# A change to a kernel

A Trainium2 kernel in raw Bass. Each change is traced through the code before it is run; then its result is given, and at the end why.

## The inputs

From the reference program:

~~~python
kernel_name = 'mk_macaron_d1_jaxref_r8_a5b7fc'
~~~

The reference program's inputs, by name, type and shape:

~~~text
L0_attn_x: float32 [1, 1024, 256]
L0_attn_Wq: float32 [256, 256]
L0_attn_Wk: float32 [256, 256]
L0_attn_Wv: float32 [256, 256]
L0_attn_Wo: float32 [256, 256]
L0_attn_norm_w: float32 [256]
L0_ffn_gate_w: float32 [16, 256]
L0_ffn_sgate_w: float32 [1, 256]
L0_ffn_w13: float32 [16, 352, 256]
L0_ffn_w2: float32 [16, 256, 176]
L0_ffn_shared_gate_up_w: float32 [1408, 256]
L0_ffn_shared_down_w: float32 [256, 704]
~~~

## The kernel

This version passes the check below. Parts that the changes do not touch are left out, as marked.

~~~python
from contextlib import ExitStack
import numpy as np
import concourse.bass as bass
from concourse import mybir
F32 = mybir.dt.float32
I32 = mybir.dt.int32
ALU = mybir.AluOpType
ACT = mybir.ActivationFunctionType
AX = mybir.AxisListType
P = 128
N = 1024
D = 256
KD = D // P
NT = N // P
HALF = 512
NE, TOPK = 16, 4
FE, FS = 176, 704
KE = FE // 2
NC = NE + 1
CH = 64
NH = 2
LN_EPS, RMS_EPS = 1e-5, 1e-6
TL = (TOPK * N + NE * (P - 1)) // P
SLOTS = TL * P
R_CF, R_ID, ROW = D, D + NE, D + NE + 4
NA = 2
NX, NY = 3, 4
NJ = 6
LAST = FS - (NJ - 1) * P
UNITS = 2 * NJ
C_ID, C_TRI, C_LE, C_SE, C_ST, C_SLOT, C_TILE = 0, 128, 384, 512, 640, 768, 768 + TL
C_ALL = C_TILE + TL
I_TOK, I_DUMP = 0, NT
I_ALL = NT + TL
def spread(a, axis, n):
    a = a.unsqueeze(axis)
    shape = list(a.shape)
    shape[axis] = n
    return a.broadcast_to(shape)
def macaron(nc, x, w13, w2, wsh1, wsh2, wgate, wkqv, woT, normw, consts, iconsts, out):
    ctx = ExitStack()
    def sb(name, shape, dt=F32):
        return ctx.enter_context(nc.sbuf_tensor(name, shape, dt))
    def sem(name):
        return ctx.enter_context(nc.semaphore(name))
    with ctx:
        ps = ctx.enter_context(nc.psum_tensor("ps", [P, 8, HALF], F32))
        slots_dram = nc.dram_tensor("slots", [SLOTS, ROW], F32, kind="Internal").ap()
        sums_dram = [[nc.dram_tensor(f"sums{f}_{a}", [N + P, D], F32, kind="Internal").ap() for a in range(NA)]
# ... lines 50 to 52 left out
        X = sb("X", [P, NT, D])
        XR = sb("XR", [P, NT, ROW])
        XT = sb("XT", [P, KD, N])
# ... lines 56 to 59 left out
        WG = sb("WG", [P, KD, NC])
        WA = sb("WA", [P, KD, 3 * D])
        WO = sb("WO", [P, NH, D])
# ... lines 63 to 66 left out
        ones = sb("ones", [P, P])
        zeros = sb("zeros", [P, ROW])
        warm = sb("warm", [P, HALF], mybir.dt.bfloat16)
        st6 = sb("st6", [P, NT, 6])
# ... lines 71 to 98 left out
        def area(at, n):
            return ar[:, at:at + n]
# ... lines 101 to 111 left out
        A = area(0, 2 * N).rearrange("p (h n) -> p h n", h=NH)
        K = area(2 * N, 2 * N).rearrange("p (h n) -> p h n", h=NH)
        Q = area(4 * N, 2 * N).rearrange("p (h n) -> p h n", h=NH)
        E1 = sb("E1", [P, NH, N])
        V = back
# ... lines 117 to 120 left out
        U = [xs_all[:, i * D:(i + 1) * D].rearrange("p (h n) -> p h n", h=NH) for i in range(2)]
        ST = [sb(f"ST{i}", [P, NH, P]) for i in range(3)]
# ... lines 123 to 125 left out
        G = sb("G", [P, NH, NT])
        SM = [sb(f"SM{p}", [P, NH * P]) for p in range(3)]
        OT = [sb(f"OT{p}", [P, NH, P]) for p in range(4)]
# ... lines 129 to 140 left out
        s_x = [sem(f"s_x{q}") for q in range(4)]
        s_cst, s_wg, s_ws, s_we, s_wa, s_fill, s_zero, s_zero2, s_out = (
            sem(n) for n in "s_cst s_wg s_ws s_we s_wa s_fill s_zero s_zero2 s_out".split())
        s_set, s_ids = sem("s_set"), sem("s_ids")
        s_mv, s_ln, s_rs, s_xn, s_tp, s_xc = (sem(n) for n in "s_mv s_ln s_rs s_xn s_tp s_xc".split())
        s_lg, s_lgc, s_ex, s_sgx, s_sel, s_rank, s_pos, s_disp, s_tab, s_chain = (
            sem(n) for n in "s_lg s_lgc s_ex s_sgx s_sel s_rank s_pos s_disp s_tab s_chain".split())
# ... lines 148 to 153 left out
        s_tmp, s_xu = sem("s_tmp"), sem("s_xu")
        a_kp, a_qp, a_sk, a_s2, a_sq, a_q, a_wo = (sem("a_" + n) for n in "kp qp sk s2 sq q wo".split())
        a_steps, a_L, a_K, a_A, a_e = (sem("a_" + n) for n in "steps L K A e".split())
        a_vp, a_v, a_kg, a_qk, a_c, a_kt, a_sc, a_kv, a_sm, a_u, a_st, a_o, a_ow = (
# ... lines 158 to 160 left out
        def wait(eng, s, v):
            if v > 0:
                eng.wait_ge(s, v)
        def half(h):
            return slice(h * HALF, (h + 1) * HALF)
        def tok(t):
            return slice(t * P, (t + 1) * P)
        def quarter(q):
            return slice(q * D, (q + 1) * D)
        def t_bank(c, t):
            return (t % 2, 6 + t % 2, 3)[c]
        B_KT, B_SC, B_KV, B_Y = 4, 5, 6, 7
        def rates_to(c, t):
            return NT // 2 * c + (t // 2 + 1 if c < 2 else t + 1)
        def ups(f, u):
            return (NJ - 1) * (2 * f + u // NJ) + min(u % NJ + 1, NJ - 1)
        def turns_of(a):
            return len(range(a, TL, NA))
        @block.sync
        def _(sp):
            for q in range(4):
                sp.dma_start(X[:, 2 * q:2 * q + 2, :], x[:, 2 * q:2 * q + 2, :]).then_inc(s_x[q], 16)
            sp.dma_start(cst[:, :], consts).then_inc(s_cst, 16)
            sp.dma_start(ics[:, :], iconsts).then_inc(s_cst, 16)
            sp.dma_start(WG[:, :, :], wgate).then_inc(s_wg, 16)
            sp.dma_start(WS1[:, :, :, :], wsh1).then_inc(s_ws, 16)
            sp.dma_start(WS2[:, :, :], wsh2).then_inc(s_ws, 16)
            sp.wait_ge(s_set, 1)
            sp.dma_start(slots_dram.rearrange("(t p) n -> p t n", p=P), spread(zeros[:, :], 1, TL)).then_inc(s_fill, 16)
            for e in range(0, NE, 4):
                sp.dma_start(W13[:, e:e + 4, :, :], w13[:, e:e + 4, :, :]).then_inc(s_we, 16)
            sp.dma_start(W2[:, :, :, :], w2).then_inc(s_we, 16)
            for a in range(NA):
                sp.dma_start(sums_dram[0][a][:, :].rearrange("(t p) n -> p t n", p=P),
                             spread(zeros[:, 0:D], 1, NT + 1)).then_inc(s_zero, 16)
            def meanwhile(i):
                if i < KD:
                    sp.dma_start(WA[:, i, :], wkqv[:, i, :]).then_inc(s_wa, 16)
                elif i == KD:
                    sp.dma_start(WO[:, :, :], woT).then_inc(s_wa, 16)
                elif i == KD + 1:
                    sp.dma_start(nw[:, :], normw).then_inc(s_wa, 16)
                elif i < KD + 2 + NA * (NT + 1):
                    a, t = divmod(i - KD - 2, NT + 1)
                    sp.dma_start(sums_dram[1][a][tok(t), :], zeros[:, 0:D]).then_inc(s_zero2, 16)
            for f in range(2):
                sp.wait_ge(s_disp, 16 * NT * TOPK * (f + 1))
                for i in range(TL):
                    wait(sp, s_hm, TL * f + i - NX + 1)
                    sp.dma_start(xs[i % NX], slots_dram[tok(i), :]).then_inc(s_xs[i % NX], 16)
                    if f == 0 and i >= NX:
                        meanwhile(i - NX)
                for a in range(NA):
                    sp.wait_ge(s_sum[a], 16 * turns_of(a) * (f + 1))
                for q in range(NT // 2):
                    wait(sp, s_xu, NT * 2 * f + 2 * q - 2 if q >= 2 else 0)
                    for a in range(NA):
                        rows = sums_dram[f][a][2 * q * P:(2 * q + 2) * P, :].rearrange("(t p) n -> p t n", p=P)
                        sp.dma_start(acb[q % 2][:, a, :, :], rows).then_inc(s_acb[q % 2], 16)
            for t in range(NT):
                sp.wait_ge(s_xu, 2 * NT + t + 1)
                sp.dma_start(out[tok(t), :], X[:, t, :]).then_inc(s_out, 16)
            sp.wait_ge(s_out, 16 * NT)
        @block.tensor
        def _(pe):
            def keep_warm(n, bank):
                for _ in range(n):
                    pe.matmul(ps[:, bank, :], warm[:, 0:P], warm[:, :], start=True, stop=True)
            def turned(c, t):
                pe.wait_ge(s_xn, NT * c + t + 1)
                wait(pe, s_xc, NT * c + t - (1 if c < 2 else 0))
                for k in range(KD):
                    mm = pe.transpose(ps[:, t_bank(c, t), k * P:(k + 1) * P], XR[:, t, k * P:(k + 1) * P], ident)
                mm.then_inc(s_tp, 1)
            def logits(f, t):
                pe.wait_ge(s_xc, NT * 2 * f + t + 1)
                for k in range(KD):
                    mm = pe.matmul(ps[:, 2, t * NC:(t + 1) * NC], XT[:, k, tok(t)], WG[:, k, :], start=k == 0, stop=k == KD - 1)
                if t == NT - 1:
                    mm.then_inc(s_lg, 1)
            def ranks(f):
                pe.wait_ge(s_sel, f + 1)
                pe.matmul(ps[:, 3, 0:NT * NE], ones[:, :], upto[:, :, :].rearrange("p e t -> p t e"), start=True, stop=False)
                pe.matmul(ps[:, 3, 0:NT * NE], minus_later, gt[:, :, :].rearrange("p t e -> p (t e)"), start=False, stop=True)
                pe.matmul(ps[:, 3, NT * NE:NT * NE + NE], ones[:, :], upto[:, :, NT - 1], start=True, stop=True).then_inc(s_rank, 1)
            def unit_in(f, u):
# ... lines 247 to 251 left out
                for k in range(KD):
                    mm = pe.matmul(ps[:, 4 + u % 2, :], WS1[:, k, 2 * (NJ - 1) if last else j, :], XT[:, k, half(h)],
                                   start=k == 0, stop=k == KD - 1)
                mm.then_inc(s_ug, 1)
                if not last:
                    for k in range(KD):
                        mm = pe.matmul(ps[:, 6 + u % 2, :], WS1[:, k, NJ - 1 + j, :], XT[:, k, half(h)],
                                       start=k == 0, stop=k == KD - 1)
                    mm.then_inc(s_uu, 1)
            def unit_out(f, u):
                h, j = u // NJ, u % NJ
                if j == 0:
                    if h == 0:
                        pe.wait_ge(s_xc, NT * (2 * f + 1))
                    else:
                        pe.wait_ge(s_pos, f + 1)
                pe.wait_ge(s_uh, UNITS * f + u + 1)
                rows = slice(0, LAST if j == NJ - 1 else P)
                for i in range(4):
                    mm = pe.matmul(ps[:, 2 * h + i // 2, i % 2 * D:(i % 2 + 1) * D], Hs[u % 2][rows, tok(i)], WS2[rows, j, :],
                                   start=j == 0 and i % 2 == 0, stop=j == NJ - 1, skip_group_check=True)
                mm.then_inc(s_u2, 1)
            def slot_turn(f, i):
                pe.wait_ge(s_xs[i % NX], 16 * (len(range(i % NX, TL, NX)) * f + i // NX + 1))
                if i < 2:
                    pe.wait_ge(s_xsh, NT * f + NT // 2)
                wait(pe, s_xtc, TL * f + i - 1)
                for k in range(KD):
                    mm = pe.transpose(ps[:, i % 2, k * P:(k + 1) * P], xs[i % NX][:, k * P:(k + 1) * P], ident)
                mm.then_inc(s_tx, 1)
            def slot_in(f, i, e):
                if i == 0:
                    pe.wait_ge(s_we, 80)
                pe.wait_ge(s_xtc, TL * f + i + 1)
                if i < 2:
                    pe.wait_ge(s_uh, UNITS * (f + 1))
                else:
                    pe.wait_ge(s_hm, TL * f + i - 1)
                for k in range(KD):
                    w = W13[:, bass.ds(e, 1), k, :].rearrange("p a n -> p (a n)")
                    mm = pe.matmul(ps[:, 4 + i % 2, 0:2 * FE], xt[i % 2][:, k * P:(k + 1) * P], w, start=k == 0, stop=k == KD - 1)
                mm.then_inc(s_l1, 1)
            def slot_hidden(f, i):
                pe.wait_ge(s_hm, TL * f + i + 1)
                wait(pe, s_htc, TL * f + i - 1)
                for c in range(2):
                    mm = pe.transpose(ps[0:KE, 6 + i % 2, c * P:(c + 1) * P], hm[i % 2][:, c * KE:(c + 1) * KE], ident)
                mm.then_inc(s_ht, 1)
            def slot_out(f, i, e):
                if i < 2:
                    pe.wait_ge(s_xsh, NT * (f + 1))
                wait(pe, s_y, TL * f + i - 1)
                pe.wait_ge(s_htc, TL * f + i + 1)
                for c in range(2):
                    w = W2[:, bass.ds(e, 1), c, :].rearrange("p a n -> p (a n)")
                    mm = pe.matmul(ps[:, 2 + i % 2, 0:D], ht[i % 2][:, c * P:(c + 1) * P], w, start=c == 0, stop=c == 1)
                mm.then_inc(s_l2, 1)
            def expert(i):
                return nc.values_load(tab[0:1, i:i + 1], engines=[mybir.EngineType.PE], min_val=0, max_val=NE - 1,
                                      skip_runtime_bounds_check_because="a count of tiles, held at the last expert's number")
            def ffn(f):
                if f == 0:
                    pe.wait_ge(s_cst, 32)
                    pe.wait_ge(s_wg, 16)
                    for t in range(NT + 1):
                        if t < NT:
                            turned(0, t)
                        if t > 0:
                            logits(0, t - 1)
                unit_in(f, 0)
                unit_in(f, 1)
                ranks(f)
                unit_out(f, 0)
                for u in range(2, UNITS):
                    unit_in(f, u)
                    unit_out(f, u - 1)
                unit_out(f, UNITS - 1)
                pe.wait_ge(s_tab, f + 1)
                slot_turn(f, 0)
                e = [None] * TL
                e[0] = expert(0)
                for i in range(TL + 1):
                    if i > 0:
                        slot_hidden(f, i - 1)
                    if i < TL:
                        slot_in(f, i, e[i])
                    if i + 1 < TL:
                        slot_turn(f, i + 1)
                    if i > 0:
                        slot_out(f, i - 1, e[i - 1])
                    if i + 1 < TL:
                        e[i + 1] = expert(i + 1)
            def attention():
                pe.wait_ge(s_wa, 64)
                for t in range(NT):
                    turned(1, t)
                def project(h, e, cols, bank, done):
                    for k in range(KD):
                        mm = pe.matmul(ps[:, bank + 2 * h + e, :], WA[:, k, cols + e * P:cols + (e + 1) * P], XT[:, k, half(h)],
                                       start=k == 0, stop=k == KD - 1)
                    mm.then_inc(done, 1)
                for cols, bank, done in ((0, 0, a_kp), (D, 4, a_qp)):
                    for h in range(2):
                        pe.wait_ge(s_xc, NT + (4 * h + 4 if cols == 0 else NT))
                        for e in range(NH):
                            project(h, e, cols, bank, done)
                for t in range(NT):
                    pe.wait_ge(a_sk, t // 2 + 1)
                    for k in range(KD):
                        mm = pe.matmul(ps[:, t // 2, t % 2 * D:(t % 2 + 1) * D], XT[:, k, tok(t)], WA[:, k, 2 * D:3 * D],
                                       start=k == 0, stop=k == KD - 1)
                    if t % 2 == 1:
                        mm.then_inc(a_vp, 1)
                pe.wait_ge(a_q, 4)
                keep_warm(8, B_KT)
                def turn_k(t):
                    pe.wait_ge(a_kg, t + 1)
                    wait(pe, a_kt, t)
                    for h in range(NH):
                        mm = pe.transpose(ps[:, B_KT, h * P:(h + 1) * P], Kg[t % 2][:, h, :], ident)
                    mm.then_inc(a_c, 1)
                def scores(t):
                    pe.wait_ge(a_qk, t + 1)
                    wait(pe, a_sm, t)
                    for h in range(NH):
                        mm = pe.matmul(ps[:, B_SC, h * P:(h + 1) * P], Kg[t % 2][:, h, :], Qd[t % 4][:, h, :], start=True, stop=True)
                    mm.then_inc(a_sc, 1)
                def kv(t):
                    pe.wait_ge(a_kt, t + 1)
                    pe.wait_ge(a_v, t // 2 + 1)
                    wait(pe, a_u, t)
                    for h in range(NH):
                        mm = pe.matmul(ps[:, B_KV, h * P:(h + 1) * P], Kt[t % 2][:, h * P:(h + 1) * P], V[:, t, h * P:(h + 1) * P],
                                       start=True, stop=True)
                    mm.then_inc(a_kv, 1)
                def outputs(t):
                    pe.wait_ge(a_sm, t + 1)
                    wait(pe, a_ow, t - 1)
                    pe.wait_ge(a_v, max(t // 2, t % 2) + 1)
                    wait(pe, a_st, t)
                    for h in range(NH):
                        to = ps[:, t % 2, h * P:(h + 1) * P]
                        mm = pe.matmul(to, V[:, t, h * P:(h + 1) * P], SM[t % 3][:, h * P:(h + 1) * P], start=True, stop=t == 0)
                        if t > 0:
                            mm = pe.matmul(to, ST[t % 3][:, h, :], Qd[t % 4][:, h, :], start=False, stop=True)
                    mm.then_inc(a_o, 1)
                def product(t):
                    if t == 0:
                        pe.wait_ge(a_wo, 1)
                    pe.wait_ge(a_ow, t + 1)
                    wait(pe, s_xu, NT + t if t > 0 else 0)
                    for k in range(NH):
                        pe.matmul(ps[:, B_Y, 0:D], OT[t % 4][:, k, :], WO[:, k, :], start=k == 0, stop=k == NH - 1)
                    pe.wait_ge(f_sq, t + 1)
                    for k in range(NH):
                        mm = pe.matmul(ps[:, B_Y, D:D + 1], Os[t % 2][:, k, :], ones[:, 0:1], start=k == 0, stop=k == NH - 1)
                    mm.then_inc(f_y, 1)
                for i in range(NT + 6):
# ... lines 410 to 420 left out
                        pe.wait_ge(a_v, NT // 2)
                    if 5 <= i < NT + 5:
                        turned(2, i - 5)
                    if i >= 6:
                        logits(1, i - 6)
            pe.wait_ge(s_set, 1)
            keep_warm(6, 3)
            ffn(0)
            attention()
            ffn(1)
        @block.scalar
        def _(act):
            chain = [0]
            def rates(c, t, n):
                some = slice(t, t + n)
                act.wait_ge(s_mv, NT * c + t + n)
                act.activation(lnv[:, some], mv[:, some, 1], ACT.Ln, bias=eps_ln[:, :]).then_inc(s_ln, 1)
                act.wait_ge(s_ln, rates_to(c, t))
                act.activation(rstd[:, some], lnv[:, some], ACT.Exp, scale=-0.5).then_inc(s_rs, 1)
            def copied(c, t):
                act.wait_ge(s_tp, NT * c + t + 1)
                src = ps[:, t_bank(c, t), 0:D].rearrange("p (k n) -> p k n", k=KD)
                act.activation(XT[:, :, tok(t)], src, ACT.Copy).then_inc(s_xc, 1)
            def norm(c):
                rates(c, 0, 2)
                rates(c, 2, 2)
                for q in range(2, 4):
                    copied(c, 2 * q - 4)
                    copied(c, 2 * q - 3)
                    rates(c, 2 * q, 2)
                for t in range(4, NT):
                    copied(c, t)
            def router(f):
                act.wait_ge(s_lgc, f + 1)
                act.activation(ex[:, :, :], lg[:, :, :], ACT.Exp).then_inc(s_ex, 1)
                sgate = ps[:, 2, 0:NT * NC].rearrange("p (t c) -> p t c", c=NC)[:, :, NE]
                act.activation(sgt[:, :], sgate, ACT.Exp, scale=-1.0).then_inc(s_sgx, 1)
            def unit(f, u):
                act.wait_ge(s_ug, UNITS * f + u + 1)
                wait(act, s_uh, UNITS * f + u - 1)
                rows = slice(0, LAST if u % NJ == NJ - 1 else P)
                act.activation(Sg[u % 2][rows, :], ps[rows, 4 + u % 2, :], ACT.Silu).then_inc(s_usi, 1)
            def slots(f):
                def turned(i):
                    act.wait_ge(s_tx, TL * f + i + 1)
                    wait(act, s_l1, TL * f + i - 1)
                    act.activation(xt[i % 2], ps[:, i % 2, 0:D], ACT.Copy).then_inc(s_xtc, 1)
                def silu(i):
                    act.wait_ge(s_l1, TL * f + i + 1)
                    wait(act, s_hm, TL * f + i - 1)
                    act.activation(sg[i % 2], ps[:, 4 + i % 2, 0:FE], ACT.Silu).then_inc(s_sil, 1)
                turned(0)
                for i in range(TL):
                    silu(i)
                    if i + 1 < TL:
                        turned(i + 1)
            def ffn(f):
                if f == 0:
                    norm(0)
                router(f)
                for u in range(UNITS):
                    unit(f, u)
                slots(f)
            def attention():
                norm(1)
                act.preload_act_table(ACT.Sigmoid)
                for i in range(5):
                    if i < 4:
                        h, e = i // 2, i % 2
                        act.wait_ge(a_kp, i + 1)
                        act.activation(A[:, e, half(h)], ps[:, i, :], ACT.Sigmoid).then_inc(a_sk, 1)
                    if i > 0:
                        h, e = (i - 1) // 2, (i - 1) % 2
                        act.wait_ge(a_sk, i)
                        act.activation(E1[:, e, half(h)], A[:, e, half(h)], ACT.Sigmoid).then_inc(a_s2, 1)
                for i in range(4):
                    h, e = i // 2, i % 2
                    act.wait_ge(a_qp, i + 1)
                    act.activation(Q[:, e, half(h)], ps[:, 4 + i, :], ACT.Sigmoid).then_inc(a_sq, 1)
                act.preload_act_table_set("natural_log_exp_and_others")
                def logs(q):
                    act.wait_ge(a_s2, 4 if q > 1 else 2)
                    act.activation(A[:, :, quarter(q)], E1[:, :, quarter(q)], ACT.Ln).then_inc(a_L, 1)
                def decays(q):
                    act.wait_ge(a_A, q + 1)
                    a = A[:, :, quarter(q)]
                    some = slice(max(2 * q, 1), 2 * q + 2)
                    act.activation(E1[:, :, quarter(q)], a, ACT.Exp)
                    act.activation(G[:, :, some], lm[:, :, some], ACT.Exp)
                    act.activation(a, a, ACT.Exp, scale=-1.0).then_inc(a_e, 1)
                def keys(t):
                    act.wait_ge(a_c, t + 1)
                    wait(act, a_kv, t - 1)
                    act.activation(Kt[t % 2][:, :], ps[:, B_KT, 0:D], ACT.Copy).then_inc(a_kt, 1)
                def state(t):
                    act.wait_ge(a_u, t)
                    wait(act, a_o, t - 2)
                    for h in range(NH):
                        ins = act.activation(ST[t % 3][:, h, :], U[(t - 1) % 2][:, h, :], ACT.Copy, scale=G[:, h, t:t + 1])
                    ins.then_inc(a_st, 1)
                def outputs(t):
                    act.wait_ge(a_o, t + 1)
                    wait(act, f_y, t - 3)
                    out_t = ps[:, t % 2, 0:NH * P].rearrange("p (h n) -> p h n", h=NH)
                    act.activation(OT[t % 4][:, :, :], out_t, ACT.Copy).then_inc(a_ow, 1)
                def rms(t):
                    act.wait_ge(f_y, t + 1)
                    act.activation(rl[:, t:t + 1], ps[:, B_Y, D:D + 1], ACT.Ln, bias=eps_rms[:, :], scale=1.0 / D).then_inc(f_ln, 1)
                    act.wait_ge(f_ln, t + 1)
                    act.activation(rr[:, t:t + 1], rl[:, t:t + 1], ACT.Exp, scale=-0.5).then_inc(f_r, 1)
                def step(i):
                    if i < NT:
                        keys(i)
                    if 4 <= i < NT + 4:
                        rates(2, i - 4, 1)
                    if 1 <= i < NT:
                        state(i)
                    if 1 <= i <= NT:
                        outputs(i - 1)
                    if 5 <= i < NT + 5:
                        copied(2, i - 5)
                    if 2 <= i < NT + 2:
                        rms(i - 2)
                logs(0)
                logs(1)
                decays(0)
                logs(2)
                logs(3)
                decays(1)
                step(0)
                decays(2)
                step(1)
                decays(3)
                for i in range(2, NT + 5):
                    step(i)
            act.preload_act_table_set("natural_log_exp_and_others")
            act.wait_ge(s_set, 1)
            ffn(0)
            act.preload_act_table_set("natural_log_exp_and_others")
            attention()
            ffn(1)
        @block.gpsimd
        def _(pool):
            def dispatch(f):
                pool.wait_ge(s_ids, 1)
                pool.wait_ge(s_fill, 16)
                pool.wait_ge(s_pos, f + 1)
                for t in range(NT):
                    for r in range(TOPK):
                        pool.indirect_dma_start(
                            out=slots_dram[:, :], out_offset=bass.IndirectOffsetOnAxis(ap=pos[:, t, r:r + 1], axis=0),
                            in_=XR[:, t, :], in_offset=None).then_inc(s_disp, 16)
            def gather_sums(f):
                pool.wait_ge((s_zero, s_zero2)[f], 16 * NA * (1, NT + 1)[f])
                for i in range(TL):
                    a = i % NA
                    pool.wait_ge(s_y, TL * f + i + 1)
                    wait(pool, s_sum[a], 16 * (turns_of(a) * f + i // NA))
                    pool.indirect_dma_start(
                        out=sums_dram[f][a][:, :], out_offset=bass.IndirectOffsetOnAxis(ap=idx[:, i:i + 1], axis=0),
                        in_=ys[i % NY], in_offset=None, compute_op=ALU.add).then_inc(s_sum[a], 16)
            pool.memset(steps[:, :], 1.0).then_inc(a_steps, 1)
            pool.wait_ge(a_steps, 1)
            pool.memset(steps[:, :].rearrange("p (c n) -> p c n", n=CH)[:, :, 0], 0.0).then_inc(a_steps, 1)
            def attention():
                def grown(t):
                    pool.wait_ge(a_e, t // 2 + 1)
                    pool.wait_ge(a_K, t // 4 + 1)
                    wait(pool, a_sc, t - 1)
                    pool.tensor_tensor(Kg[t % 2][:, :, :], K[:, :, tok(t)], A[:, :, tok(t)], ALU.mult).then_inc(a_kg, 1)
                def decayed(t):
                    pool.wait_ge(a_q, 2 * (t // 4) + 2)
                    wait(pool, a_o, t - 3)
                    pool.tensor_tensor(Qd[t % 4][:, :, :], Q[:, :, tok(t)], E1[:, :, tok(t)], ALU.mult).then_inc(a_qk, 1)
                def squares(t):
                    pool.wait_ge(a_ow, t + 1)
                    wait(pool, f_y, t - 1)
                    pool.tensor_tensor(Os[t % 2], OT[t % 4][:, :, :], OT[t % 4][:, :, :], ALU.mult).then_inc(f_sq, 1)
                for i in range(NT + 2):
                    if i < NT:
                        grown(i)
                        decayed(i)
                    if i >= 2:
                        squares(i - 2)
            dispatch(0)
            gather_sums(0)
            attention()
            dispatch(1)
            gather_sums(1)
        @block.vector
        def _(dve):
            chain = [0]
            def link(ins):
                chain[0] += 1
                ins.then_inc(s_chain, 1)
                dve.wait_ge(s_chain, chain[0])
            def experts(a):
                return spread(a, 2, NE)
            def stats(c, t):
                if c == 0:
                    dve.wait_ge(s_x[t // 2], 16)
                else:
                    dve.wait_ge(s_xu, NT * (c - 1) + t + 1)
                link(dve.bn_stats(st6[:, t, :], X[:, t, :]))
                dve.bn_aggr(mv[:, t, :], st6[:, t, :]).then_inc(s_mv, 1)
            def scale(c, t):
                dve.wait_ge(s_rs, rates_to(c, t))
                dve.wait_ge(s_mv, NT * c + t + 1)
                dve.tensor_scalar(XR[:, t, 0:D], X[:, t, :], mv[:, t, 0:1], rstd[:, t:t + 1], ALU.subtract, ALU.mult).then_inc(s_xn, 1)
            def norm(c, added):
                for t in range(NT):
                    added(t)
                    stats(c, t)
                    if t >= 3 and t % 2 == 1:
                        scale(c, t - 3)
                        scale(c, t - 2)
                scale(c, NT - 2)
                scale(c, NT - 1)
            def unit(f, u):
                dve.wait_ge(s_usi, UNITS * f + u + 1)
                if u % NJ < NJ - 1:
                    dve.wait_ge(s_uu, ups(f, u))
                wait(dve, s_u2, UNITS * f + u - 1)
                if u % NJ < NJ - 1:
                    ins = dve.tensor_tensor(Hs[u % 2], ps[:, 6 + u % 2, :], Sg[u % 2], ALU.mult)
                else:
                    ins = dve.tensor_tensor(Hs[u % 2][0:LAST, :], ps[LAST:P, 4 + u % 2, :], Sg[u % 2][0:LAST, :], ALU.mult)
                ins.then_inc(s_uh, 1)
            def shared_sums(f, h):
                dve.wait_ge(s_u2, UNITS * f + NJ * (h + 1))
                for i in range(4):
                    t = 4 * h + i
                    dve.scalar_tensor_tensor(X[:, t, :], ps[:, 2 * h + i // 2, i % 2 * D:(i % 2 + 1) * D], gate[:, t:t + 1],
                                             X[:, t, :], ALU.mult, ALU.add).then_inc(s_xsh, 1)
            def choose(f):
                dve.wait_ge(s_lg, f + 1)
                logit = ps[:, 2, 0:NT * NC].rearrange("p (t c) -> p t c", c=NC)[:, :, 0:NE]
                link(dve.tensor_reduce(t1[:, :], logit, AX.X, ALU.max))
                dve.tensor_tensor(lg[:, :, :], logit, experts(t1[:, :]), ALU.subtract).then_inc(s_lgc, 1)
                dve.wait_ge(s_ex, f + 1)
                link(dve.tensor_reduce(t1[:, :], ex[:, :, :], AX.X, ALU.add))
                link(dve.reciprocal(t2[:, :], t1[:, :]))
                link(dve.tensor_tensor(pr[:, :, :], ex[:, :, :], experts(t2[:, :]), ALU.mult))
                for t in range(NT - 1):
                    dve.max(m8[:, t, :], pr[:, t, :])
# ... lines 666 to 670 left out
                link(dve.tensor_tensor_scan(ce[:, :, :].rearrange("p t e -> p (t e)"), scan_e,
                                            eq[:, :, :].rearrange("p t e -> p (t e)"), 0.0, ALU.mult, ALU.add))
                link(dve.tensor_tensor(lg[:, :, :], ce[:, :, :], experts(t1[:, :]), ALU.add))
                link(dve.scalar_tensor_tensor(ex[:, :, :], lg[:, :, :], float(TOPK), eq[:, :, :], ALU.is_le, ALU.mult))
                link(dve.tensor_tensor(gt[:, :, :], gt[:, :, :], ex[:, :, :], ALU.add))
                link(dve.tensor_copy(ce[:, :, :].rearrange("p t e -> p (t e)").rearrange("p (e t) -> p e t", t=NT),
                                     gt[:, :, :].rearrange("p t e -> p e t")))
                dve.tensor_tensor_scan(upto[:, :, :].rearrange("p e t -> p (e t)"), scan_t,
                                       ce[:, :, :].rearrange("p t e -> p (t e)"), 0.0, ALU.mult, ALU.add).then_inc(s_sel, 1)
                dve.scalar_tensor_tensor(XR[:, :, R_CF:R_CF + NE], pr[:, :, :], 0.5, gt[:, :, :], ALU.mult, ALU.mult)
                dve.wait_ge(s_sgx, f + 1)
                link(dve.tensor_scalar(t2[:, :], sgt[:, :], 1.0, 2.0, ALU.add, ALU.mult))
                link(dve.reciprocal(gate[:, :], t2[:, :]))
            def places(f):
# ... lines 685 to 688 left out
                link(dve.tensor_copy(tf[:, :], ti[:, :]))
                link(dve.tensor_tensor_scan(cum[:, :], ones[:, 0:NE], tf[:, :], 0.0, ALU.mult, ALU.add))
                link(dve.tensor_tensor(low[:, :], cum[:, :], tf[:, :], ALU.subtract))
                link(dve.tensor_scalar(low[:, :], low[:, :], float(P), None, ALU.mult))
                rank = ps[:, 3, 0:NT * NE].rearrange("p (t e) -> p t e", e=NE)
                link(dve.tensor_tensor(lg[:, :, :], rank, spread(low[:, :], 1, NT), ALU.add))
                link(dve.scalar_tensor_tensor(ex[:, :, :], lg[:, :, :], 1.0, gt[:, :, :], ALU.add, ALU.mult))
                for t in range(NT - 1):
                    dve.max(m8[:, t, :], ex[:, t, :])
# ... lines 698 to 700 left out
            def tables(f):
                def ge(to, number, limit):
                    link(dve.tensor_tensor(cmp[:, :, :], spread(number, 2, NE), spread(limit, 1, TL), ALU.is_ge))
                    link(dve.tensor_reduce(to, cmp[:, :, :], AX.X, ALU.add))
                if f > 0:
                    dve.wait_ge(s_sum[(TL - 1) % NA], 16 * turns_of((TL - 1) % NA) * f)
                dve.tensor_copy(idx[:, :], dump_no)
                ge(v1[:, :], tile_no, cum[:, :])
                link(dve.tensor_scalar(tab[:, :], v1[:, :], float(NE - 1), None, ALU.min))
                ge(v1[:, :], slot_no, low[:, :])
                ge(v2[:, :], slot_no, high[:, :])
                dve.tensor_tensor(valid[:, :], v1[:, :], v2[:, :], ALU.subtract).then_inc(s_tab, 1)
            def slots(f):
                def expert(i):
                    return nc.values_load(tab[0:1, i:i + 1], engines=[mybir.EngineType.DVE], min_val=0, max_val=NE - 1,
                                          skip_runtime_bounds_check_because="a count of tiles, held at the last expert's number")
                def hidden(i, e):
                    dve.wait_ge(s_xs[i % NX], 16 * (len(range(i % NX, TL, NX)) * f + i // NX + 1))
                    row = xs[i % NX]
                    dve.copy_predicated(idx[:, i:i + 1], valid[:, i:i + 1], row[:, R_ID:R_ID + 1].bitcast(I32))
                    dve.wait_ge(s_sil, TL * f + i + 1)
                    wait(dve, s_ht, TL * f + i - 1)
                    dve.scalar_tensor_tensor(hm[i % 2], ps[:, 4 + i % 2, FE:2 * FE], row[:, bass.ds(e + R_CF, 1)], sg[i % 2],
                                             ALU.mult, ALU.mult).then_inc(s_hm, 1)
                def turned(i):
                    dve.wait_ge(s_ht, TL * f + i + 1)
                    wait(dve, s_l2, TL * f + i - 1)
                    dve.tensor_copy(ht[i % 2], ps[0:KE, 6 + i % 2, 0:D]).then_inc(s_htc, 1)
                def result(i):
                    dve.wait_ge(s_l2, TL * f + i + 1)
                    if i >= NY:
                        a = (i - NY) % NA
                        dve.wait_ge(s_sum[a], 16 * (turns_of(a) * f + (i - NY) // NA + 1))
                    dve.tensor_copy(ys[i % NY], ps[:, 2 + i % 2, 0:D]).then_inc(s_y, 1)
                dve.wait_ge(s_tab, f + 1)
                e = expert(0)
                for i in range(TL):
                    hidden(i, e)
                    if i + 1 < TL:
                        e = expert(i + 1)
                    if i > 0:
                        result(i - 1)
                    turned(i)
                result(TL - 1)
            def combine(f, t):
                q = t // 2
                dve.wait_ge(s_acb[q % 2], 16 * NA * (NT // 4 * f + q // 2 + 1))
                dve.wait_ge(s_xsh, NT * f + t + 1)
                dve.tensor_tensor(X[:, t, :], X[:, t, :], acb[q % 2][:, 0, t % 2, :], ALU.add).then_inc(s_tmp, 1)
                dve.wait_ge(s_tmp, NT * f + t + 1)
                dve.tensor_tensor(X[:, t, :], X[:, t, :], acb[q % 2][:, 1, t % 2, :], ALU.add).then_inc(s_xu, 1)
            def ffn(f):
                choose(f)
                places(f)
                unit(f, 0)
                unit(f, 1)
                tables(f)
                for u in range(2, NJ + 1):
                    unit(f, u)
                shared_sums(f, 0)
                for u in range(NJ + 1, UNITS):
                    unit(f, u)
                shared_sums(f, 1)
                slots(f)
            def attention():
                for h in range(2):
                    dve.wait_ge(a_s2, 2 * h + 2)
                    dve.tensor_scalar(K[:, :, half(h)], E1[:, :, half(h)], -1.0, 1.0, ALU.mult, ALU.add).then_inc(a_K, 1)
                for i in range(4):
                    h, e = i // 2, i % 2
                    dve.wait_ge(a_sq, i + 1)
                    dve.tensor_tensor(Q[:, e, half(h)], ps[:, 4 + i, :], Q[:, e, half(h)], ALU.mult).then_inc(a_q, 1)
                for k in range(NH):
                    ins = dve.tensor_scalar(WO[:, k, :], WO[:, k, :], nw[:, k:k + 1], None, ALU.mult)
                ins.then_inc(a_wo, 1)
                dve.wait_ge(a_steps, 2)
                def sums(q):
                    dve.wait_ge(a_L, q + 1)
                    for h in range(NH):
                        a = A[:, h, quarter(q)]
                        ins = dve.tensor_tensor_scan(a, steps[:, :], a, 0.0, ALU.mult, ALU.add)
                    link(ins)
                    a = A[:, :, quarter(q)].rearrange("p h (t n) -> p h t n", n=P)
                    two = slice(2 * q, 2 * q + 2)
                    dve.tensor_copy(ls[:, :, two], a[:, :, :, P - 1])
                    link(dve.tensor_copy(lf[:, :, two], a[:, :, :, CH - 1]))
                    dve.tensor_tensor(a[:, :, :, 0:CH], a[:, :, :, 0:CH], spread(lf[:, :, two], 3, CH), ALU.subtract)
                    some = slice(max(2 * q, 1), 2 * q + 2)
                    past = slice(max(2 * q, 1) - 1, 2 * q + 1)
                    dve.tensor_tensor(lm[:, :, some], ls[:, :, past], lf[:, :, some], ALU.add).then_inc(a_A, 1)
                def values(b):
                    dve.wait_ge(a_vp, b + 1)
                    dve.tensor_copy(V[:, 2 * b:2 * b + 2, :], ps[:, b, :].rearrange("p (t n) -> p t n", n=D)).then_inc(a_v, 1)
                def masked(t):
                    dve.wait_ge(a_sc, t + 1)
                    wait(dve, a_o, t - 2)
                    dve.copy_predicated(SM[t % 3][:, :], tri2, ps[:, B_SC, 0:NH * P]).then_inc(a_sm, 1)
                def summed(t):
                    dve.wait_ge(a_kv, t + 1)
                    wait(dve, a_st, t - 1)
                    kv = ps[:, B_KV, 0:NH * P].rearrange("p (h n) -> p h n", h=NH)
                    if t == 0:
                        dve.tensor_copy(U[0], kv).then_inc(a_u, 1)
                    else:
                        dve.wait_ge(a_u, t)
                        for h in range(NH):
                            ins = dve.scalar_tensor_tensor(U[t % 2][:, h, :], U[(t - 1) % 2][:, h, :], G[:, h, t:t + 1], kv[:, h, :],
                                                           ALU.mult, ALU.add)
                        ins.then_inc(a_u, 1)
                def added(t):
                    dve.wait_ge(f_r, t + 1)
                    dve.scalar_tensor_tensor(X[:, t, :], ps[:, B_Y, 0:D], rr[:, t:t + 1], X[:, t, :],
                                             ALU.mult, ALU.add).then_inc(s_xu, 1)
                for q in range(4):
                    sums(q)
                    values(q)
                for i in range(NT + 4):
                    if i < NT:
                        masked(i)
                    if 1 <= i < NT:
                        summed(i - 1)
                    if 3 <= i < NT + 3:
                        added(i - 3)
                        stats(2, i - 3)
                    if i >= 4:
                        scale(2, i - 4)
            dve.memset(zeros[:, :], 0.0)
            dve.memset(warm[:, :], 0.0)
            dve.memset(ones[:, :], 1.0)
            dve.memset(eps_ln[:, :], LN_EPS)
            dve.memset(eps_rms[:, :], RMS_EPS)
            dve.memset(one[:, :], 1.0).then_inc(s_set, 1)
            for a in range(3):
                dve.memset(SM[a][:, :], 0.0)
            dve.memset(XR[:, :, R_ID:ROW], 0.0)
            norm(0, lambda t: None)
            dve.wait_ge(s_cst, 32)
            dve.tensor_copy(XR[:, :, R_ID:R_ID + 1].bitcast(I32), token_no.unsqueeze(2)).then_inc(s_ids, 1)
            ffn(0)
            norm(1, lambda t: combine(0, t))
            attention()
            ffn(1)
            for t in range(NT):
                combine(1, t)
def layout(inputs):
    a = {k: np.asarray(v) for k, v in inputs.items()}
    def tiles(w):
        return np.ascontiguousarray(w.reshape(-1, P, w.shape[1]).transpose(1, 0, 2))
# ... lines 849 to 852 left out
    wsh1 = blocks.reshape(2 * NJ - 1, P, KD, P).transpose(3, 2, 0, 1)
    wsh2 = np.concatenate([sd.T, np.zeros((NJ * P - FS, D), sd.dtype)]).reshape(NJ, P, D).transpose(1, 0, 2)
    s, t = np.arange(P)[:, None], np.arange(P)[None, :]
    tri = (s <= t).astype(np.float32)
    c = np.zeros((P, C_ALL), np.float32)
    c[:, C_ID:C_ID + P] = np.eye(P)
    c[:, C_TRI:C_TRI + P] = tri
# ... lines 860 to 864 left out
    c[:, C_TILE:C_TILE + TL] = np.arange(TL)
    ic = np.zeros((P, I_ALL), np.int32)
    ic[:, I_TOK:I_TOK + NT] = np.arange(NT) * P + s
    ic[:, I_DUMP:I_DUMP + TL] = N + s
# ... lines 869 to 881 left out
def kernel(**inputs):
    import concourse.bacc as bacc
    from concourse.bass_utils import run_bass_kernel_spmd
    nc = bacc.Bacc("TRN2", target_bir_lowering=False, num_devices=1)
    arrays = layout(inputs)
    args = [nc.dram_tensor(k, v.shape, mybir.dt.from_np(v.dtype), kind="ExternalInput").ap() for k, v in arrays.items()]
    out = nc.dram_tensor("out_t", (N, D), F32, kind="ExternalOutput").ap()
    macaron(nc, *args, out)
    r = run_bass_kernel_spmd(nc, [arrays], core_ids=[0])
    return np.ascontiguousarray(r.results[0]["out_t"].reshape(1, N, D))
~~~

## The check

Each version is built for the chip and then run in the instruction-level simulator with its race detector on. The run must end, and the outputs must be finite and agree with the reference within bounds. A version can fail by a data race, a semaphore race, a deadlock, NaN or inf, wrong values, a read of memory that it has not written, or a refusal by the build. The simulator fills memory that was never written with NaN and refuses most reads of bytes that still belong to an earlier tile.

## Change 1, to the kernel above

~~~diff
--- before.py
+++ after.py
@@ -186,7 +186,7 @@
             sp.dma_start(WS1[:, :, :, :], wsh1).then_inc(s_ws, 16)
             sp.dma_start(WS2[:, :, :], wsh2).then_inc(s_ws, 16)
             sp.wait_ge(s_set, 1)
-            sp.dma_start(slots_dram.rearrange("(t p) n -> p t n", p=P), spread(zeros[:, :], 1, TL)).then_inc(s_fill, 16)
+            sp.dma_start(slots_dram[0:P, :], zeros[:, :]).then_inc(s_fill, 16)
             for e in range(0, NE, 4):
                 sp.dma_start(W13[:, e:e + 4, :, :], w13[:, e:e + 4, :, :]).then_inc(s_we, 16)
             sp.dma_start(W2[:, :, :, :], w2).then_inc(s_we, 16)
~~~

### Trace

1. The single hunk is in the sync block. The fill DMA wrote all TL tiles of `slots_dram` from `spread(zeros[:, :], 1, TL)`. It now writes `slots_dram[0:P, :]` from `zeros[:, :]`, with the same `s_fill` increment of 16. Buffers touched: `slots_dram` rows 128 to SLOTS-1 lose their fill; `zeros` and `s_fill` keep their roles.

2. Shapes. `slots_dram` is [SLOTS, ROW], with ROW = D + NE + 4 = 276. `slots_dram[0:P, :]` is [128, 276] and `zeros` is [P, ROW], also [128, 276]. Both are F32, one side is DRAM and the other SBUF, and the DMA is issued from sync. The operands are legal. `sp.wait_ge(s_set, 1)` still precedes it, and the memset of `zeros` comes before the memset that increments `s_set`.

3. Semaphores. `s_fill` reaches 16 from one DMA, and the only wait is `pool.wait_ge(s_fill, 16)` in `dispatch`. The count matches, so no wait is left unmet. The scatter still comes after the remaining fill, so rows 0 to 127 are ordered for writing.

4. Size of the table. TL = (TOPK * N + NE * (P - 1)) // P = (4096 + 2032) // 128 = 6128 // 128 = 47. SLOTS = 47 * 128 = 6016 rows. The scatter writes NT * TOPK = 32 indirect DMAs of 128 rows, 4096 rows in all, each at a position of its own. At least 6016 - 4096 = 1920 rows receive no dispatched token, whatever the routing.

5. Who else writes `slots_dram`? The printed writers are the fill and the `indirect_dma_start` in `dispatch`. Round f = 1 dispatches again into the same tensor, but round 0 reads first. After the change, at most 128 of the 1920 undispatched rows can be zeroed by the fill, so at least 1792 rows stay unwritten in round 0. The tensor is `kind="Internal"`, which has no input data behind it.

6. Who reads them? In the sync block, for f = 0, `sp.wait_ge(s_disp, 512)` and then for i in 0..46: `sp.dma_start(xs[i % NX], slots_dram[tok(i), :])`. Trip 0 reads rows 0..127, which are filled. Trip 23 reads rows 2944..3071, where each expert's last, partial tile has tail rows that nobody wrote. Trip 46 reads rows 5888..6015. Every row of the table is read without a condition, so the unwritten rows are certainly read.

7. Could the unused rows be masked before they matter? `valid` guards `copy_predicated(idx[:, i:i + 1], valid[:, i:i + 1], row[:, R_ID:R_ID + 1].bitcast(I32))`, so the row index of an empty slot stays at the dump row. That mask protects the scatter's destination only. The data columns have no predicate: `pe.transpose(ps[:, i % 2, ...], xs[i % NX][:, k * P:(k + 1) * P], ident)` takes all 128 partitions.

8. Follow a NaN row. The transpose is a matmul with an identity, as the Trainium skill states for the PE-mode transpose; whether the NaN stays in its column or spreads by NaN times 0, it enters `ps` and then `xt`. `slot_in` multiplies it by W13, giving NaN in 4 + i % 2. `silu` and `scalar_tensor_tensor` carry it to `hm`, including the coefficient `row[:, bass.ds(e + R_CF, 1)]`, itself NaN. `slot_out` and `result` put it in `ys`, and the add scatter would put it in the dump rows of `sums_dram`.

9. Is the dump part harmless to the output? The combine reads rows `2 * q * P:(2 * q + 2) * P`, up to N only, so dump rows N..N+127 are not read. A value kept to its own row would not reach `out`. That saves the final tensor only in the case where nothing objects on the way; the simulator fills unwritten memory with NaN, and the check also counts NaN on the way and unwritten reads.

10. Which comes first? The bytes at issue are plain DRAM that no instruction wrote. The first objectionable event is the `xs` load or its first use, in an early tile of round 0. The load is a DMA copying NaN fill; the first compute consumer is the transpose, or the `copy_predicated` on the ID column. The fill appears as non-finite values rather than as bytes of a freed tile. All indices are in bounds.

11. Races: removing fill writes removes no wait, and `s_disp` still orders the dispatch before the loads. The smaller DMA only finishes sooner. Deadlock has no source, as every count is unchanged.

12. Forecast: the gaps of the slot table are read as NaN fill and travel through the expert matmuls on every schedule. The failure should be reported as NaN met on the way. A report as an unwritten read is the nearer alternative, and a pass would need the simulator to tolerate NaN confined to dump rows.

Verdict before the run: it produces NaN or inf (chance of passing: 6 in 100).

### Result

The version produced NaN or inf.

~~~text
NonfiniteError: slots has 1380 nan elements, 3.90625%
~~~

## Why change 1 failed

Another version passed the same check. Against the failing version (the hunks that bear on the fault; 9 others are left out):

~~~diff
--- before.py
+++ after.py
@@ -186,7 +186,7 @@
             sp.dma_start(WS1[:, :, :, :], wsh1).then_inc(s_ws, 16)
             sp.dma_start(WS2[:, :, :], wsh2).then_inc(s_ws, 16)
             sp.wait_ge(s_set, 1)
-            sp.dma_start(slots_dram[0:P, :], zeros[:, :]).then_inc(s_fill, 16)
+            sp.dma_start(slots_dram.rearrange("(t p) n -> p t n", p=P), spread(zeros[:, :], 1, TL)).then_inc(s_fill, 16)
             for e in range(0, NE, 4):
                 sp.dma_start(W13[:, e:e + 4, :, :], w13[:, e:e + 4, :, :]).then_inc(s_we, 16)
             sp.dma_start(W2[:, :, :, :], w2).then_inc(s_we, 16)
~~~

The original fill wrote zeros to all TL = 47 tiles of `slots_dram`. The changed line, `sp.dma_start(slots_dram[0:P, :], zeros[:, :])`, writes tile 0 only. `dispatch` then writes NT * TOPK * P = 4096 of the 6016 rows, so in the first round at least 1920 - 128 = 1792 rows are never written. The sync queue waits for `s_disp` and loads every tile whole: `sp.dma_start(xs[i % NX], slots_dram[tok(i), :])`.

The message fits one such load. A tile holds 128 * 276 = 35328 elements, and 1380 = 5 * 276, which is 5 rows of 128, or 3.90625%. The tile is likely one of an expert whose padding is 5 rows. It is not tile 0, which is zero-filled; the message does not name its index. The rule that unwritten memory is NaN comes from the check.

Hunk 1 of the repair restores the full fill, which gives every padding row defined data: a cure.

On a chip the load would fetch whatever bytes lay there. `copy_predicated(idx..., valid...)` keeps invalid rows at the dump index, so finite leftovers would stay out of `out`. Leftover NaN or inf would pass through `pe.transpose` with the identity, and whether it can spread to other rows is left open. Harm is therefore unclear (not run).

The trace in hindsight. The forecast was right. Steps 4 to 6 decided it: 6016 slots against 4096 dispatched rows, a fill of one tile, and an unconditional load of all 47. Step 6 goes too far with "Trip 23 reads rows 2944..3071, where each expert's last, partial tile has tail rows that nobody wrote". Those are the 128 rows of a single tile, and whether that tile has padding depends on the routing. Step 10 left open "the `xs` load or its first use". The message names `slots`, not `xs` or a PSUM bank, so the DRAM source itself was reported, likely at the load; the path in step 8 was not needed. Step 5 rested on the printed writers.

To carry over. When an initial fill of a scattered table is shortened, count the rows that the scatter is sure to write against the rows that later loads read whole; a mask on the destination index does not define the data of the padding rows.
